# A change to a kernel

A Trainium2 kernel in Tile for eight cores. Each change is traced through the code before it is run; then its result is given, and at the end why.

## The inputs

From the reference program:

~~~python
kernel_name = 'mk_adaln_d1_jaxref_r4_8fd093'
~~~

The reference program's inputs, by name, type and shape, before any split over the cores:

~~~text
L0_attn_x: bfloat16 [4, 2048, 256]
L0_attn_Wq_down: bfloat16 [256, 1024]
L0_attn_Wk_down: bfloat16 [256, 1024]
L0_attn_Wv_down: bfloat16 [256, 1024]
L0_attn_Wq_up_c: bfloat16 [64, 8]
L0_attn_Wq_up_e: bfloat16 [64, 8]
L0_attn_Wk_up_c: bfloat16 [64, 8]
L0_attn_Wk_up_e: bfloat16 [64, 8]
L0_attn_Wv_up: bfloat16 [64, 16]
L0_attn_Wc: bfloat16 [256, 256]
L0_ffn_gate_w: bfloat16 [12, 256]
L0_ffn_expert_bias: bfloat16 [12]
L0_ffn_w1: bfloat16 [8, 512, 256]
L0_ffn_w2: bfloat16 [8, 256, 512]
L0_c: bfloat16 [4, 256]
L0_wmod: bfloat16 [256, 1536]
~~~

## The kernel

This version passes the check below. Parts that the changes do not touch are left out, as marked.

~~~python
import contextlib
import numpy as np
import ml_dtypes
import concourse.bass as bass
import concourse.tile as tile
from concourse import mybir
F32 = mybir.dt.float32
BF = mybir.dt.bfloat16
F16 = mybir.dt.float16
I32 = mybir.dt.int32
ACT = mybir.ActivationFunctionType
ALU = mybir.AluOpType
AX = mybir.AxisListType
PS = bass.MemoryType.PSUM
SHIFT = 45.0
NSUB = 32
# ... lines 17 to 23 stand in the diff
    return {
        "L0_attn_x": (("core_a", "core_b"), None, None),
        "L0_c": (("core_a", "core_b"), None),
        "L0_ffn_w1": (e8, None, None),
        "L0_ffn_w2": (e8, None, None),
    }
def _tables():
    bf = ml_dtypes.bfloat16
    inv = (1.0 / 10000.0 ** (np.arange(0, 8, 2, dtype=np.float32) / 8)).astype(np.float32)
    fr = np.arange(2048, dtype=np.float32)[:, None] * inv[None, :]
# ... lines 34 to 55 left out
    tri = np.zeros((128, NSUB), np.float32)
    tri[:NSUB] = np.where(np.arange(NSUB)[None, :] <= np.arange(NSUB)[:, None], 0.0, -1e30)
    onec = np.zeros((128, 1), np.float32)
    onec[24::32] = 1.0
    rep = lambda a: np.tile(a, (1, 4, 1)).astype(np.float16)
    eye = np.eye(128, dtype=np.float32)
    return dict(tk=rep(tk), cq=rep(cq), sq=rep(sq), mask=mask.astype(bf), tri=tri, onec=onec,
                idb=eye.astype(bf), idh=eye.astype(np.float16))
def kernel(tc, ins, outs):
    nc = tc.nc
    out = outs[0]
    T = _tables()
# ... lines 68 to 83 stand in the diff
        xw = xin.rearrange("(w i two) c -> two i w c", two=2, i=64)
        X = cp.tile([128, 16, 256], BF, name="X")
        def load_x(a, b):
            nc.sync.dma_start(out=X[0:64, a:b, :], in_=xw[bass.ds(par, 1), :, a:b, :].squeeze(0))
# ... lines 88 to 115 stand in the diff
        mask = cp.tile([128, 64], BF, name="mask")
        tri = cp.tile([128, NSUB], F32, name="tri")
# ... lines 118 to 130 stand in the diff
        nc.sync.dma_start(out=w2n[:], in_=ins["L0_ffn_w2"][0].rearrange("(b p) f -> p b f", p=128))
        nc.sync.dma_start(out=wmod[:, :, 512:1536], in_=wmv[:, :, 512:1536])
        load_x(8, 16)
        load_tab(tk, "tk", 1024, 2048)
        load_tab(cq, "cq", 512, 1024)
        load_tab(sq, "sq", 512, 1024)
        XO = cp.tile([128, 8, 256], BF, name="XO")
        nc.sync.dma_start(out=XO[:], in_=xin.rearrange("(j r two) c -> two r j c", two=2, r=128)[bass.ds(par, 1)].squeeze(0))
        wc = cp.tile([128, 2, 256], BF, name="wc")
        nc.sync.dma_start(out=wc[:], in_=ins[NP + "Wc"].rearrange("(h p) l -> p h l", p=128))
        gw = cp.tile([12, 256], BF, name="gw")
        nc.sync.dma_start(out=gw[:], in_=ins["L0_ffn_gate_w"][:, :])
        eb = cp.tile([128, 12], BF, name="eb")
        nc.sync.dma_start(out=eb[:], in_=ins["L0_ffn_expert_bias"][:].partition_broadcast(128))
        bd = {}
        spec = {"ka": (32, [(0, "k_up_c", 0), (8, "k_up_e", 0), (16, "k_up_e", 1)]),
                "qa": (32, [(0, "q_up_c", 0), (8, "q_up_e", 0), (16, "q_up_e", 0)]),
                "qb": (32, [(8, "q_up_e", 1), (16, "q_up_e", 1)]),
                "v": (16, [(0, "v_up", 0)])}
# ... lines 150 to 169 stand in the diff
                    s = wu[src]
                    o = bd[vn][sl, hh * width + off:hh * width + off + s.shape[1]]
                    if not rot:
                        POOL.tensor_copy(out=o, in_=s[sl, :])
                    else:
                        ov = o.rearrange("p (i two) -> p i two", two=2)
# ... lines 176 to 181 stand in the diff
        sc = cp.tile([128, 2], BF, name="sc")
        DVE.tensor_scalar(out=sc[:], in0=th0[:], scalar1=0.5, scalar2=None, op0=ALU.mult)
        modc = cp.tile([128, 4, 2], F32, name="modc")
        def mod_cols(ks, ms):
            ps = mm_ps()
            for k, m in zip(ks, ms):
                for h in range(2):
                    for kk in range(2):
                        PE.matmul(ps[:, 2 * k + h:2 * k + h + 1], wmod[:, kk, m * 256 + h * 128:m * 256 + h * 128 + 128], sc[:, kk:kk + 1], start=kk == 0, stop=kk == 1)
            k0 = ks[0]
            DVE.tensor_scalar(out=modc[:, k0, :], in0=ps[:, 2 * k0:2 * k0 + 2], scalar1=0.0, scalar2=None, op0=ALU.add)
            DVE.tensor_scalar(out=modc[:, k0 + 1, :], in0=ps[:, 2 * k0 + 2:2 * k0 + 4], scalar1=1.0, scalar2=None, op0=ALU.add)
        def rsqrt(dst, src, n, eng=None):
            eng = eng or DVE
            v = wp.tile([128, n], F32, name=f"rs_v{n}")
            eng.tensor_scalar(out=v[:], in0=src, scalar1=1e-5, scalar2=None, op0=ALU.add)
            y = wp.tile([128, n], I32, name=f"rs_y{n}")
            eng.tensor_scalar(out=y[:], in0=v[:].bitcast(I32), scalar1=1, scalar2=None, op0=ALU.arith_shift_right)
# ... lines 200 to 209 stand in the diff
            n = b - a
            st = wp.tile([128, n, 6], F32, name=f"st{n}")
# ... lines 212 to 234 stand in the diff
            dT[n] = prp.tile([128, 8, 256], F16, name="wdT" + n)
            ps = big_ps(BF)
            for b in range(8):
                for h in range(2):
                    PE.transpose(ps[:, b * 256 + h * 128:b * 256 + h * 128 + 128], wd[n][:, h, b * 128:b * 128 + 128], idb[:])
            for i in range(2):
                eng_copy(out=dT[n][:, 4 * i:4 * i + 4, :].rearrange("p a b -> p (a b)"), in_=ps[:, 1024 * i:1024 * i + 1024])
        weff = {}
        def fold_m(vn, n, eng_copy):
            width = spec[vn][0]
            weff[vn] = cp.tile([128, 2, 16 * width], F16, name="weff" + vn)
            ps = big_ps()
            for h in range(2):
                for b in range(8):
                    PE.matmul(ps[:, 512 * h + b * 2 * width:512 * h + (b + 1) * 2 * width], dT[n][:, b, h * 128:h * 128 + 128], bd[vn][:], start=True, stop=True)
            eng_copy(out=weff[vn][:], in_=ps[:].rearrange("p (h n) -> p h n", h=2)[:, :, 0:16 * width])
        act_copy = lambda out, in_: ACTE.copy(out, in_)
        dve_copy = lambda out, in_: DVE.tensor_copy(out=out, in_=in_)
        kT = [cp.tile([128, 16, 128], F16, name=f"kT{g}") for g in range(4)]
        qT = [cp.tile([128, 1024], F16, name=f"qT{g}") for g in range(4)]
        def k_proj(g, a, b):
            n = 128 * (b - a)
            ps = mm_ps()
            for h in range(2):
                PE.matmul(ps[:, 0:n], weff["ka"][:, h, g * 128:g * 128 + 128], hT[:, h, a:b, :], start=h == 0, stop=h == 1)
            DVE.scalar_tensor_tensor(out=kT[g][:, a:b, :].rearrange("p a b -> p (a b)"), in0=ps[:, 0:n], scalar=onec[:], in1=tk[:, 128 * a:128 * b], op0=ALU.add, op1=ALU.mult)
        def v_proj(w2):
            ps = mm_ps()
            for w in range(2):
                for h in range(2):
                    PE.matmul(ps[:, w * 256:w * 256 + 256], hT[:, h, 2 * w2 + w, :], weff["v"][:, h, :], start=h == 0, stop=h == 1)
            ACTE.copy(V[:, 2 * w2:2 * w2 + 2, :, 0:16], ps[:].rearrange("p (w h d) -> p w h d", w=2, h=16))
        def kblk_fill(g):
            for e in range(4):
                DVE.tensor_copy(out=kblk[g][32 * e:32 * e + 32, NSUB * e:NSUB * e + NSUB], in_=kT[g][32 * e:32 * e + 32, 0, 0:NSUB])
        mzi = [0]
# ... lines 271 to 291 stand in the diff
            mx = wp.tile([128, 4, 4], F32, name="mx")
            src = ps[:, 0:nj * 4 * NSUB].rearrange("p (j h k) -> p j h k", j=nj, h=4)
# ... lines 294 to 314 stand in the diff
                for hf, z in enumerate(zt_):
                    for e in range(4):
                        a = q0 + 256 * hf
                        nc.sync.dma_start(out=z[32 * e:32 * e + 32, e, :], in_=qT[g][32 * e:32 * e + 32, a:a + 256])
        zmap = {}
        ZB = {(0, 1): (0, 1), (0, 2): (2, 3), (0, 3): (4, 5)}
        for g in range(4):
            ZB[512, g] = (g,)
            ZB[768, g] = ((4 + g) % 6,)
# ... lines 324 to 383 stand in the diff
                for kk in range(2):
                    PE.matmul(ps[:, 0:256], scb[:, kk, :], wmod[:, kk, m * 256:m * 256 + 256], start=kk == 0, stop=kk == 1)
                s = wp.tile([128, 256], F32, name="gsg", bufs=1)
                g = cp.tile([128, 256], F32, name=nm)
                a = wp.tile([128, 256], F32, name="gab", bufs=1)
                DVE.tensor_scalar(out=s[:], in0=ps[:, 0:256], scalar1=0.0, scalar2=2.0, op0=ALU.is_ge, op1=ALU.mult)
                DVE.tensor_scalar(out=g[:], in0=ps[:, 0:256], scalar1=-1.0, scalar2=None, op0=ALU.mult)
# ... lines 391 to 398 stand in the diff
            POOL.memset(dg[:], 0.0)
# ... lines 400 to 410 stand in the diff
                PE.transpose(ps[:, h * 16:h * 16 + 12], gw[:, h * 128:h * 128 + 128], idb[0:12, 0:12])
# ... lines 412 to 441 stand in the diff
            segs = []
            for kb in range((q0 + w) // 64):
                s = max(q0, 64 * kb)
                segs.append((kb, s, q0 + w - s))
            full = [s for s in segs if s[0] * 64 < q0]
            diag = [s for s in segs if s[0] * 64 >= q0]
            bins = []
            for s in sorted(full, key=lambda t: -t[2]) + sorted(diag, key=lambda t: -t[2]):
                for b in bins:
                    if sum(t[2] for t in b) + s[2] <= 512:
                        b.append(s)
                        break
                else:
                    bins.append([s])
            return bins
        units = []
        for c in range(len(CH)):
# ... lines 459 to 496 left out
        def emit_pv(u):
            c, g = u["c"], u["g"]
            Q0, W = CH[c]
            nj = W // 128
            if u["first"]:
                acc = accs[0] = aps.tile([128, 4, 4, 17], F32, name="acc")
                n = nj * 68
                PE.matmul(acc[:].rearrange("p a b c -> p (a b c)")[:, 0:n], zer[:, 0:128], zer[:, 0:n], start=True, stop=False, skip_group_check=True)
# ... lines 505 to 507 left out
            for kb, q0, w in u["segs"]:
                q = q0 - Q0
                e0 = q + w
                while q < e0:
                    n = 128 - q % 128
                    for e in range(2):
                        hd = 2 * u["pr"] + e
                        oo = o + q - (q0 - Q0)
                        PE.matmul(acc[q % 128:q % 128 + n, q // 128, hd, :], P[:, e, oo:oo + n], V[:, kb, 4 * g + hd, :],
                                  start=False, stop=False, skip_group_check=True)
                    q += n
                o += w
            if u["last"]:
                rc = wp.tile([128, 4, 4, 1], F32, name="rc")
# ... lines 522 to 545 stand in the diff
                    for h in range(2):
# ... lines 547 to 575 stand in the diff
                    PE.matmul(ps[:, j * 12:j * 12 + 12], h2T[:, h, j * 128:j * 128 + 128], cst["gwT"][:, h, :], start=h == 0, stop=h == 1)
            sh = [128, nj, 12]
            lg = fp.tile([128, 4, 12], F32, name="lg")[:, 0:nj]
            DVE.tensor_tensor(out=lg, in0=ps[:, 0:12 * nj].rearrange("p (a b) -> p a b", a=nj), in1=eb[:].unsqueeze(1).to_broadcast(sh), op=ALU.add)
            t8 = fp.tile([128, 4, 8], F32, name="t8")
            for j in range(nj):
                DVE.max(out=t8[:, j, :], in_=lg[:, j, :])
            gv = fp.tile([128, 4, 12], F32, name="gv")[:, 0:nj]
# ... lines 584 to 601 stand in the diff
            cur = {}
            def second(e, j2):
                n2 = min(2, nj)
                ps = mm_ps()
                for jj in range(n2):
                    j = 2 * j2 + jj
                    if e == 8:
                        for h in range(2):
                            PE.matmul(ps[:, jj * 256:jj * 256 + 256], h2T[:, h, j * 128:j * 128 + 128], cst["dg"][:, h, :], start=h == 0, stop=h == 1)
                    else:
                        for b in range(4):
                            PE.matmul(ps[:, jj * 256:jj * 256 + 256], hid[e][:, b, j * 128:j * 128 + 128], w2T[:, e, b, :], start=b == 0, stop=b == 3)
                for jj in range(n2):
# ... lines 615 to 652 stand in the diff
            every = gp.tile([128, 8, n * 256], BF, name=f"every{n}")
            with tc.collective(replica_groups=[list(range(8))], shared_outs=[every[:]], sems=1) as cc:
                (recv,) = cc.sems
                inc = cc.remote_dma_broadcast_einops(every[:], R[:, a:a + n].rearrange("p a b -> p (a b)"), remote_sem=recv, repeat="R p f -> S p R f")
                cc.wait_inc(recv, inc, acquire=[every[:]])
            def flush():
                for s in range(8):
                    ov = out[s // 2].rearrange("(j r two) c -> two r j c", two=2, r=128)
                    eng = nc.sync if (c < 3 or s % 2 == 0) else ACTE
                    eng.dma_start(out=ov[s % 2, :, J + a:J + a + n, :], in_=every[:, s, :].rearrange("p (j d) -> p j d", j=n))
            flushes.append((now[0] + 16, flush))
        gathers = []
        def poll(force=False):
            while flushes and (force or flushes[0][0] <= now[0]):
                flushes.pop(0)[1]()
                if gathers and not flushes:
                    gather(*gathers.pop(0))
            if gathers and not flushes:
                gather(*gathers.pop(0))
                if force:
# ... lines 673 to 739 stand in the diff
~~~

## The check

Each version is built for the chip and then run in the instruction-level simulator with its race detector on. The run must end, and the outputs must be finite and agree with the reference within bounds. A version can fail by a data race, a semaphore race, a deadlock, NaN or inf, wrong values, a read of memory that it has not written, or a refusal by the build. The simulator fills memory that was never written with NaN and refuses most reads of bytes that still belong to an earlier tile. Tile gives a tile its slot at its first write; tiles of one tag take their slots in the order in which the code first writes them, while other ready work may be reordered; a deadlock over slots is found when the kernel is built.

## Change 1, to the kernel above

~~~diff
--- before.py
+++ after.py
@@ -17,7 +17,7 @@
 NP = "L0_attn_"
 CH = [(0, 512), (512, 256), (768, 128), (896, 128)]
 LAG = 3
-B_PE, B_DVE = 520.0, 850.0
+BUDGET = [430.0, 680.0, 650.0, 600.0]
 GAP = "gap"
 def input_shard_spec():
     e8 = ("core_a", "core_b", "hbm")
@@ -68,16 +68,25 @@
     dram = {k: nc.inline_tensor(v, name="tab_" + k) for k, v in T.items()}
     par = nc.sync.snap(nc.sync.partition_id() % 2)
     PE, DVE, ACTE, POOL = nc.tensor, nc.vector, nc.scalar, nc.gpsimd
-    with contextlib.ExitStack() as es:
+    with contextlib.ExitStack() as es, contextlib.ExitStack() as es2:
         cp = es.enter_context(tc.tile_pool(name="const", bufs=1))
         wp = es.enter_context(tc.tile_pool(name="work", bufs=2))
         pp = es.enter_context(tc.tile_pool(name="pt", bufs=LAG + 2))
         sps = es.enter_context(tc.tile_pool(name="sps", bufs=2, space=PS))
         aps = es.enter_context(tc.tile_pool(name="aps", bufs=1, space=PS))
-        mps = es.enter_context(tc.tile_pool(name="mps", bufs=3, space=PS))
+        mps = es.enter_context(tc.tile_pool(name="mps", bufs=1, space=PS))
         es.enter_context(tc.manual_schedule())
+        rot = {"i": 0, "f": 0, "ffn": False}
+        def bank(i, dt):
+            return mps.tile([128, 512 if dt == F32 else 1024], dt, name=f"b{i}")
         def mm_ps(dt=F32):
-            return mps.tile([128, 512 if dt == F32 else 1024], dt, name="mm")
+            if rot["ffn"]:
+                return bank(2, dt)
+            rot["i"] += 1
+            return bank(rot["i"] % 3, dt)
+        def f1_ps():
+            rot["f"] += 1
+            return bank(rot["f"] % 2, F32)
         def big_ps(dt=F32):
             return sps.tile([128, 1024 if dt == F32 else 2048], dt, name="s")
         xin = ins[NP + "x"][0]
@@ -88,28 +97,33 @@
             nc.sync.dma_start(out=X[64:128, a:b, :], in_=xw[bass.ds(1 - par, 1), :, a:b, :].squeeze(0))
         pro = contextlib.ExitStack()
         prp = pro.enter_context(tc.tile_pool(name="pro", bufs=1))
+        load_x(0, 4)
+        load_x(4, 8)
         cT = cp.tile([128, 2], BF, name="cT")
         ACTE.dma_start(out=cT[:], in_=ins["L0_c"].rearrange("o (h p) -> p (o h)", p=128), allow_slow_non_contiguous=True)
         idb = cp.tile([128, 128], BF, name="idb")
         ACTE.dma_start(out=idb[:], in_=dram["idb"][:, :])
-        load_x(0, 8)
         wu = {}
-        for n in ("k_up_c", "k_up_e", "q_up_c", "q_up_e", "v_up"):
-            d = 16 if n == "v_up" else 8
-            wu[n] = prp.tile([128, d], BF, name="wu" + n)
-            POOL.dma_start(out=wu[n][0:64, :], in_=ins[f"{NP}W{n}"][:, :])
-            POOL.dma_start(out=wu[n][64:128, :], in_=ins[f"{NP}W{n}"][:, :])
         wd = {}
         wmod = cp.tile([128, 2, 1536], BF, name="wmod")
         wmv = ins["L0_wmod"].rearrange("(h p) l -> p h l", p=128)
+        def load_wu(n, eng):
+            d = 16 if n == "v_up" else 8
+            wu[n] = prp.tile([128, d], BF, name="wu" + n)
+            eng.dma_start(out=wu[n][0:64, :], in_=ins[f"{NP}W{n}"][:, :])
+            eng.dma_start(out=wu[n][64:128, :], in_=ins[f"{NP}W{n}"][:, :])
         def load_wd(n):
             wd[n] = prp.tile([128, 2, 1024], BF, name="wd" + n)
-            ACTE.dma_start(out=wd[n][:], in_=ins[f"{NP}W{n}_down"].rearrange("(h p) l -> p h l", p=128))
+            nc.sync.dma_start(out=wd[n][:], in_=ins[f"{NP}W{n}_down"].rearrange("(h p) l -> p h l", p=128))
+        load_wu("k_up_c", POOL)
+        load_wu("k_up_e", POOL)
+        load_wu("q_up_c", POOL)
+        load_wu("q_up_e", POOL)
         load_wd("k")
-        ACTE.dma_start(out=wmod[:, :, 0:512], in_=wmv[:, :, 0:512])
         load_wd("q")
+        nc.sync.dma_start(out=wmod[:, :, 0:512], in_=wmv[:, :, 0:512])
         idh = cp.tile([128, 128], F16, name="idh")
-        ACTE.dma_start(out=idh[:], in_=dram["idh"][:, :])
+        nc.sync.dma_start(out=idh[:], in_=dram["idh"][:, :])
         tk = cp.tile([128, 2048], F16, name="tk")
         cq = cp.tile([128, 1024], F16, name="cq")
         sq = cp.tile([128, 1024], F16, name="sq")
@@ -118,13 +132,14 @@
         onec = cp.tile([128, 1], F32, name="onec")
         def load_tab(t, n, a, b):
             nc.sync.dma_start(out=t[:, a:b], in_=dram[n][bass.ds(par, 1), :, a:b].squeeze(0))
+        nc.sync.dma_start(out=onec[:], in_=dram["onec"][:, :])
         load_tab(tk, "tk", 0, 1024)
+        load_wd("v")
+        load_wu("v_up", nc.sync)
         load_tab(cq, "cq", 0, 512)
         load_tab(sq, "sq", 0, 512)
         nc.sync.dma_start(out=tri[:], in_=dram["tri"][:, :])
-        nc.sync.dma_start(out=onec[:], in_=dram["onec"][:, :])
         load_tab(mask, "mask", 0, 64)
-        load_wd("v")
         w1n = prp.tile([128, 4, 256], BF, name="w1n")
         nc.sync.dma_start(out=w1n[:], in_=ins["L0_ffn_w1"][0].rearrange("(b p) c -> p b c", p=128))
         w2n = prp.tile([128, 2, 512], BF, name="w2n")
@@ -150,20 +165,8 @@
         for vn, (width, _) in spec.items():
             bd[vn] = prp.tile([128, 2 * width], F16, name="bd" + vn)
             POOL.memset(bd[vn][:], 0.0)
-        kblk = [cp.tile([128, 4 * NSUB], F16, name=f"kblk{g}") for g in range(4)]
-        for g in range(4):
-            POOL.memset(kblk[g][:], 0.0)
-        mzs = [cp.tile([128, 4, 128], F16, name=f"mz{i}") for i in range(2)]
-        for m in mzs:
-            POOL.memset(m[:], 0.0)
-        Z = [cp.tile([128, 4, 256], F16, name=f"Z{i}") for i in range(6)]
-        for z in Z:
-            POOL.memset(z[:], 0.0)
-        zer = cp.tile([128, 272], BF, name="zer")
-        POOL.memset(zer[:], 0.0)
-        V = cp.tile([128, 16, 16, 17], BF, name="V")
-        POOL.memset(V[:, :, :, 16:17], 1.0)
-        for vn, (width, parts) in spec.items():
+        def bd_fill(vn):
+            width, parts = spec[vn]
             for hh in range(2):
                 sl = slice(64 * hh, 64 * hh + 64)
                 for (off, src, rot) in parts:
@@ -176,6 +179,22 @@
                         sv = s[sl, :].rearrange("p (i two) -> p i two", two=2)
                         POOL.tensor_scalar(out=ov[:, :, 0], in0=sv[:, :, 1], scalar1=-1.0, scalar2=None, op0=ALU.mult)
                         POOL.tensor_copy(out=ov[:, :, 1], in_=sv[:, :, 0])
+        for vn in ("ka", "qa", "qb"):
+            bd_fill(vn)
+        kblk = [cp.tile([128, 4 * NSUB], F16, name=f"kblk{g}") for g in range(4)]
+        for g in range(4):
+            POOL.memset(kblk[g][:], 0.0)
+        mzs = [cp.tile([128, 4, 128], F16, name=f"mz{i}") for i in range(2)]
+        for m in mzs:
+            POOL.memset(m[:], 0.0)
+        Z = [cp.tile([128, 4, 256], F16, name=f"Z{i}") for i in range(6)]
+        bd_fill("v")
+        zer = cp.tile([128, 272], BF, name="zer")
+        POOL.memset(zer[:], 0.0)
+        V = cp.tile([128, 16, 16, 17], BF, name="V")
+        POOL.memset(V[:, :, :, 16:17], 1.0)
+        for z in Z:
+            POOL.memset(z[:], 0.0)
         th0 = wp.tile([128, 2], F32, name="th0")
         ACTE.activation(th0[:], cT[:], ACT.Tanh, scale=0.5)
         DVE.scalar_tensor_tensor(out=th0[:], in0=th0[:], scalar=1.0, in1=cT[:], op0=ALU.add, op1=ALU.mult)
@@ -200,10 +219,10 @@
             eng.tensor_scalar(out=y[:], in0=y[:], scalar1=-1.0, scalar2=float(0x5F3759DF), op0=ALU.mult, op1=ALU.add)
             yf = y[:].bitcast(F32)
             t = wp.tile([128, n], F32, name=f"rs_t{n}")
-            for it in range(3):
+            for it in range(2):
                 eng.tensor_tensor(out=t[:], in0=yf, in1=yf, op=ALU.mult)
                 eng.scalar_tensor_tensor(out=t[:], in0=t[:], scalar=-0.5, in1=v[:], op0=ALU.mult, op1=ALU.mult)
-                eng.scalar_tensor_tensor(out=dst if it == 2 else yf, in0=t[:], scalar=1.5, in1=yf, op0=ALU.add, op1=ALU.mult)
+                eng.scalar_tensor_tensor(out=dst if it == 1 else yf, in0=t[:], scalar=1.5, in1=yf, op0=ALU.add, op1=ALU.mult)
         hT = cp.tile([128, 2, 16, 128], F16, name="hT")
         lnt = {}
         def ln_stats(a, b):
@@ -212,23 +231,25 @@
             mv = wp.tile([128, n, 2], F32, name=f"mv{n}")
             for w in range(n):
                 DVE.bn_stats(out=st[:, w, :], in_=X[:, a + w, :])
+            for w in range(n):
                 DVE.bn_aggr(out=mv[:, w, :], in_=st[:, w, :])
             rstd = wp.tile([128, n], F32, name=f"rstd{n}")
             rsqrt(rstd[:], mv[:, :, 1], n)
-            nmr = wp.tile([128, n], F32, name=f"nmr{n}")
-            DVE.scalar_tensor_tensor(out=nmr[:], in0=mv[:, :, 0], scalar=-1.0, in1=rstd[:], op0=ALU.mult, op1=ALU.mult)
             for w in range(n):
-                lnt[a + w] = (rstd[:, w:w + 1], nmr[:, w:w + 1])
+                lnt[a + w] = (mv[:, w, 0:1], rstd[:, w:w + 1])
         zt = {}
         def ln_z(i):
             z = wp.tile([128, 256], F16, name="z", bufs=8)
-            ACTE.activation(z[:], X[:, i, :], ACT.Identity, bias=lnt[i][1], scale=lnt[i][0])
+            DVE.tensor_scalar(out=z[:], in0=X[:, i, :], scalar1=lnt[i][0], scalar2=lnt[i][1], op0=ALU.subtract, op1=ALU.mult)
             zt[i] = z
         def ln_t(a, ps):
             for w in range(4):
                 for h in range(2):
                     PE.transpose(ps[:, h * 512 + w * 128:h * 512 + w * 128 + 128], zt[a + w][:, h * 128:h * 128 + 128], idh[:])
-        def ln_h(a, h, ps):
+        def ln_h(a, h, ps, dve=False):
+            if dve:
+                DVE.tensor_scalar(out=hT[:, h, a:a + 4, :].rearrange("p a b -> p (a b)"), in0=ps[:, h * 512:h * 512 + 512], scalar1=modc[:, 1, h:h + 1], scalar2=modc[:, 0, h:h + 1], op0=ALU.mult, op1=ALU.add)
+                return
             ACTE.activation(hT[:, h, a:a + 4, :].rearrange("p a b -> p (a b)"), ps[:, h * 512:h * 512 + 512], ACT.Identity, bias=modc[:, 0, h:h + 1], scale=modc[:, 1, h:h + 1])
         dT = {}
         def fold_t(n, eng_copy):
@@ -271,21 +292,22 @@
         def q_steps(g, q0, w):
             cs = slice(q0, q0 + w)
             nj = w // 128
+            yield (1.03 * w, "m")
             pa = mm_ps()
             for h in range(2):
                 PE.matmul(pa[:, 0:w], weff["qa"][:, h, g * 128:g * 128 + 128], hT[:, h, q0 // 64:(q0 + w) // 64, 0:64], start=h == 0, stop=h == 1)
             ta = wp.tile([128, 512], F16, name="ta")
             DVE.tensor_tensor(out=ta[:, 0:w], in0=pa[:, 0:w], in1=cq[:, cs], op=ALU.mult)
-            yield (.84 * w, 1.2 * w)
+            yield (1.03 * w, "m")
             pb = mm_ps()
             for h in range(2):
                 PE.matmul(pb[:, 0:w], weff["qb"][:, h, g * 128:g * 128 + 128], hT[:, h, q0 // 64:(q0 + w) // 64, 0:64], start=h == 0, stop=h == 1)
             tb = wp.tile([128, 512], F16, name="tb")
             DVE.tensor_tensor(out=tb[:, 0:w], in0=pb[:, 0:w], in1=sq[:, cs], op=ALU.mult)
-            yield (.84 * w, 1.2 * w)
             DVE.tensor_tensor(out=qT[g][:, cs], in0=ta[:, 0:w], in1=tb[:, 0:w], op=ALU.add)
-            yield (0, .65 * w)
-            yield GAP
+            yield GAP
+            yield GAP
+            yield (60 * nj, "m")
             ps = mm_ps()
             for j in range(nj):
                 PE.matmul(ps[:, j * 4 * NSUB:(j + 1) * 4 * NSUB], qT[g][:, q0 + 128 * j:q0 + 128 * j + 128], kblk[g][:], start=True, stop=True)
@@ -294,21 +316,20 @@
             if q0 == 0:
                 tm = wp.tile([128, 4, NSUB], F32, name="tm")
                 DVE.tensor_tensor(out=tm[:], in0=src[:, 0], in1=tri[:].unsqueeze(1).to_broadcast([128, 4, NSUB]), op=ALU.add)
+                DVE.tensor_reduce(out=mx[:, 1:nj, :], in_=src[:, 1:nj], axis=AX.X, op=ALU.max)
                 DVE.tensor_reduce(out=mx[:, 0, :], in_=tm[:], axis=AX.X, op=ALU.max)
-                DVE.tensor_reduce(out=mx[:, 1:nj, :], in_=src[:, 1:nj], axis=AX.X, op=ALU.max)
             else:
                 DVE.tensor_reduce(out=mx[:, 0:nj, :], in_=src, axis=AX.X, op=ALU.max)
             mz = mzs[mzi[0] % 2]
             mzi[0] += 1
             DVE.tensor_scalar(out=mz[:, 0:nj, :].rearrange("p j (h r) -> p j h r", r=32)[:, :, :, 24], in0=mx[:, 0:nj, :], scalar1=SHIFT, scalar2=-1.0, op0=ALU.add, op1=ALU.mult)
-            yield (60 * nj, 200 + 1.2 * w)
-            yield GAP
-            yield GAP
+            yield GAP
+            yield GAP
+            yield (60 * nj, "m")
             psr = mm_ps()
             for j in range(nj):
                 PE.matmul(psr[:, j * 128:j * 128 + 128], mz[:, j, :], idh[:], start=True, stop=True)
             DVE.tensor_tensor(out=qT[g][:, cs], in0=qT[g][:, cs], in1=psr[:, 0:w], op=ALU.add)
-            yield (60 * nj, 1.2 * w)
             if (q0, g) != (0, 0):
                 zt_ = [Z[i] for i in ZB[q0, g]]
                 zmap[q0, g] = zt_
@@ -324,60 +345,63 @@
         def prep(g, ka, kb, q0, w):
             for a in range(ka, kb, 4):
                 b = min(a + 4, kb)
+                yield (131 * (b - a), "m")
                 k_proj(g, a, b)
-                yield (107 * (b - a), 150 * (b - a))
                 if a == 0:
                     kblk_fill(g)
-                    yield (0, 280)
             yield from q_steps(g, q0, w)
-            yield GAP
         def drain(gen):
             for _ in gen:
                 pass
         fold_t("k", act_copy)
+        fold_m("ka", "k", act_copy)
+        fold_t("q", act_copy)
+        fold_m("qa", "q", act_copy)
+        fold_m("qb", "q", act_copy)
+        ln_stats(0, 8)
         mod_cols((0, 1), (0, 1))
-        ln_stats(0, 8)
-        fold_t("q", act_copy)
         for i in range(8):
             ln_z(i)
-        ps4 = {}
+        fold_t("v", act_copy)
         for a in (0, 4):
-            ps4[a] = mm_ps(F16)
-            ln_t(a, ps4[a])
-            for h in range(2):
-                ln_h(a, h, ps4[a])
-        fold_m("ka", "k", dve_copy)
-        fold_m("qa", "q", dve_copy)
-        fold_m("qb", "q", act_copy)
+            ps = mm_ps(F16)
+            ln_t(a, ps)
+            for h in range(2):
+                ln_h(a, h, ps, h == 1)
+        fold_m("v", "v", act_copy)
         drain(prep(0, 0, 8, 0, 512))
-        fold_t("v", act_copy)
-        fold_m("v", "v", act_copy)
         for w2 in range(4):
             v_proj(w2)
         WO = prp.tile([128, 2048], BF, name="WO")
-        ps = big_ps(BF)
-        for h in range(2):
-            for b in range(4):
-                PE.transpose(ps[:, h * 512 + b * 128:h * 512 + b * 128 + 128], w1n[:, b, h * 128:h * 128 + 128], idb[:])
-        for b in range(4):
-            for h in range(2):
-                PE.transpose(ps[:, 1024 + b * 256 + h * 128:1024 + b * 256 + h * 128 + 128], w2n[:, h, b * 128:b * 128 + 128], idb[:])
         WT = cp.tile([128, 8, 2048], BF, name="WT")
-        ACTE.copy(WO[:, 0:1024], ps[:, 0:1024])
-        DVE.tensor_copy(out=WO[:, 1024:2048], in_=ps[:, 1024:2048])
-        with tc.collective(replica_groups=[list(range(8))], shared_outs=[WT[:]], sems=1) as cc:
-            (recv,) = cc.sems
-            inc = cc.remote_dma_broadcast_einops(WT[:], WO[:], remote_sem=recv, repeat="R p f -> S p R f")
-            cc.wait_inc(recv, inc, acquire=[WT[:]])
         w1T = WT[:, :, 0:1024].rearrange("p e (h f) -> p e h f", h=2)
         w2T = WT[:, :, 1024:2048].rearrange("p e (b d) -> p e b d", b=4)
+        def expert_t():
+            yield (550, "m")
+            ps = mm_ps(BF)
+            for h in range(2):
+                for b in range(4):
+                    PE.transpose(ps[:, h * 512 + b * 128:h * 512 + b * 128 + 128], w1n[:, b, h * 128:h * 128 + 128], idb[:])
+            DVE.tensor_copy(out=WO[:, 0:1024], in_=ps[:])
+            yield GAP
+            yield (550, "m")
+            ps = mm_ps(BF)
+            for b in range(4):
+                for h in range(2):
+                    PE.transpose(ps[:, b * 256 + h * 128:b * 256 + h * 128 + 128], w2n[:, h, b * 128:b * 128 + 128], idb[:])
+            DVE.tensor_copy(out=WO[:, 1024:2048], in_=ps[:])
+            with tc.collective(replica_groups=[list(range(8))], shared_outs=[WT[:]], sems=1) as cc:
+                (recv,) = cc.sems
+                inc = cc.remote_dma_broadcast_einops(WT[:], WO[:], remote_sem=recv, repeat="R p f -> S p R f")
+                cc.wait_inc(recv, inc, acquire=[WT[:]])
+            pro.close()
         cst = {}
         def consts():
+            yield (250, "m")
             scb = cp.tile([128, 2, 128], BF, name="scb")
             for h in range(2):
                 DVE.tensor_copy(out=scb[:, h, :], in_=sc[:, h:h + 1].to_broadcast([128, 128]))
             mod_cols((2, 3), (3, 4))
-            yield (250, 400)
             yield GAP
             def gate_bc(m, nm):
                 ps = mm_ps()
@@ -391,8 +415,8 @@
                 DVE.scalar_tensor_tensor(out=a[:], in0=ps[:, 0:256], scalar=0.25, in1=g[:], op0=ALU.max, op1=ALU.max)
                 DVE.scalar_tensor_tensor(out=g[:], in0=s[:], scalar=-1.0, in1=a[:], op0=ALU.add, op1=ALU.mult)
                 cst[nm] = g
+            yield (270, "m")
             gate_bc(5, "gb")
-            yield (220, 1200)
             gbh = cp.tile([128, 256], BF, name="gbh")
             POOL.tensor_scalar(out=gbh[:], in0=cst["gb"][:], scalar1=0.5, scalar2=None, op0=ALU.mult)
             dg = cp.tile([128, 2, 256], F16, name="dg")
@@ -400,11 +424,14 @@
             for h in range(2):
                 POOL.tensor_tensor(out=dg[:, h, 128 * h:128 * h + 128], in0=idh[:], in1=cst["gb"][:, 128 * h:128 * h + 128], op=ALU.mult)
             cst["dg"] = dg
+            yield GAP
+            yield (270, "m")
             gate_bc(2, "ga")
-            yield (220, 1200)
             wcg = cp.tile([128, 2, 256], F16, name="wcg")
             POOL.tensor_tensor(out=wcg[:], in0=wc[:], in1=cst["ga"][:].unsqueeze(1).to_broadcast([128, 2, 256]), op=ALU.mult)
             cst["wcg"] = wcg
+            yield GAP
+            yield (100, "m")
             gwT = cp.tile([128, 2, 12], F16, name="gwT")
             ps = mm_ps(BF)
             for h in range(2):
@@ -412,30 +439,29 @@
             DVE.tensor_copy(out=gwT[:], in_=ps[:, 0:32].rearrange("p (h d) -> p h d", h=2)[:, :, 0:12])
             cst["gwT"] = gwT
             cst["gbh"] = gbh
-            yield (120, 100)
         def scale_w2():
             for e in range(8):
                 POOL.tensor_tensor(out=w2T[:, e], in0=w2T[:, e], in1=cst["gbh"][:].unsqueeze(1).to_broadcast([128, 4, 256]), op=ALU.mult)
-                yield (0, 0)
+                yield GAP
         def ln_late(a):
+            yield (300, "")
             ln_stats(a, a + 4)
-            yield (0, 2600)
+            yield GAP
             yield GAP
             for i in range(4):
+                yield (100, "")
                 ln_z(a + i)
-                yield (100, 0)
-            yield GAP
+            yield GAP
+            yield (600, "m")
             ps = mm_ps(F16)
             ln_t(a, ps)
-            yield (600, 0)
-            yield GAP
-            for h in range(2):
-                ln_h(a, h, ps)
-                yield (300, 0)
+            for h in range(2):
+                ln_h(a, h, ps, h == 1)
+            yield GAP
         def v_late(a, b):
             for w2 in range(a // 2, b // 2):
+                yield (530, "m")
                 v_proj(w2)
-                yield (430, 0)
         y = cp.tile([128, 8, 256], F16, name="y")
         def bins_of(c):
             q0, w = CH[c]
@@ -522,24 +548,27 @@
                 DVE.reciprocal(rc[:, 0:nj], acc[:, 0:nj, :, 16:17])
                 DVE.tensor_tensor(out=y[:, Q0 // 128:Q0 // 128 + nj, 64 * g:64 * g + 64].rearrange("p j (h d) -> p j h d", h=4), in0=acc[:, 0:nj, :, 0:16],
                                   in1=rc[:, 0:nj].to_broadcast([128, nj, 4, 16]), op=ALU.mult)
-        def ffn(c):
+        ff = {}
+        def pre(c):
             q0, w = CH[c]
             nj = w // 128
             J = q0 // 128
-            x1 = fp.tile([128, 4, 256], F32, name="x1")[:, 0:nj]
+            rot["ffn"] = True
+            x1 = fp.tile([128, 4, 256], F32, name="x1", bufs=2)[:, 0:nj]
             yT = fp.tile([128, 2, 512], F16, name="yT")[:, :, 0:w]
+            yield (120 * nj, "m")
             ps = mm_ps(F16)
             for j in range(nj):
                 for h in range(2):
                     PE.transpose(ps[:, h * 512 + j * 128:h * 512 + j * 128 + 128], y[:, J + j, h * 128:h * 128 + 128], idh[:])
             DVE.tensor_copy(out=yT, in_=ps[:].rearrange("p (h n) -> p h n", h=2)[:, :, 0:w])
-            yield (120 * nj, 270 * nj)
             yield GAP
             yield GAP
             st = fp.tile([128, 4, 6], F32, name="st2")
             mv = fp.tile([128, 4, 2], F32, name="mv2")
+            n2 = min(2, nj)
             for j2 in range((nj + 1) // 2):
-                n2 = min(2, nj)
+                yield (270 * n2, "m")
                 ps = mm_ps()
                 for jj in range(n2):
                     j = 2 * j2 + jj
@@ -547,29 +576,35 @@
                         PE.matmul(ps[:, jj * 256:jj * 256 + 256], yT[:, h, j * 128:j * 128 + 128], cst["wcg"][:, h, :], start=h == 0, stop=h == 1)
                 DVE.tensor_tensor(out=x1[:, 2 * j2:2 * j2 + n2, :], in0=ps[:, 0:256 * n2].rearrange("p (a b) -> p a b", a=n2), in1=XO[:, J + 2 * j2:J + 2 * j2 + n2, :], op=ALU.add)
                 for jj in range(n2):
-                    j = 2 * j2 + jj
-                    DVE.bn_stats(out=st[:, j, :], in_=x1[:, j, :])
-                    DVE.bn_aggr(out=mv[:, j, :], in_=st[:, j, :])
-                yield (220 * n2, 700 * n2)
+                    DVE.bn_stats(out=st[:, 2 * j2 + jj, :], in_=x1[:, 2 * j2 + jj, :])
+            yield GAP
+            for j in range(nj):
+                DVE.bn_aggr(out=mv[:, j, :], in_=st[:, j, :])
             rstd = fp.tile([128, 4], F32, name="rstd2")
             rsqrt(rstd[:, 0:nj], mv[:, 0:nj, 1], nj)
-            yield (0, 1200)
+            yield GAP
             z2 = fp.tile([128, 4, 256], F16, name="z2")
             for j in range(nj):
+                yield (0, "")
                 DVE.tensor_scalar(out=z2[:, j, :], in0=x1[:, j, :], scalar1=mv[:, j, 0:1], scalar2=rstd[:, j:j + 1], op0=ALU.subtract, op1=ALU.mult)
-                yield (0, 280)
-            yield GAP
-            yield GAP
-            h2T = fp.tile([128, 2, 512], F16, name="h2T")
+                if j % 2:
+                    yield GAP
+            yield GAP
+            h2T = fp.tile([128, 2, 512], F16, name="h2T", bufs=2)
+            yield (120 * nj, "m")
             ps = mm_ps(F16)
             for j in range(nj):
                 for h in range(2):
                     PE.transpose(ps[:, h * 512 + j * 128:h * 512 + j * 128 + 128], z2[:, j, h * 128:h * 128 + 128], idh[:])
             for h in range(2):
                 DVE.tensor_scalar(out=h2T[:, h, 0:w], in0=ps[:, h * 512:h * 512 + w], scalar1=modc[:, 3, h:h + 1], scalar2=modc[:, 2, h:h + 1], op0=ALU.mult, op1=ALU.add)
-                yield (120 * nj / 2, 100 + 1.1 * w)
-            yield GAP
-            yield GAP
+            yield GAP
+            yield GAP
+            gt = fp.tile([128, 4, 12], F32, name="gt", bufs=2)[:, 0:nj]
+            wz = fp.tile([128, 4], F32, name="wz", bufs=2)
+            R = fp.tile([128, 4, 256], BF, name="R", bufs=2)[:, 0:nj]
+            ff[c] = (x1, h2T, gt, wz, R)
+            yield (60 * nj, "m")
             ps = mm_ps()
             for j in range(nj):
                 for h in range(2):
@@ -584,18 +619,23 @@
             mk = fp.tile([128, 4, 12], F32, name="mk")[:, 0:nj]
             DVE.tensor_tensor(out=gv, in0=lg, in1=t8[:, 0:nj, 0:1].to_broadcast(sh), op=ALU.subtract)
             DVE.tensor_tensor(out=mk, in0=lg, in1=t8[:, 0:nj, 1:2].to_broadcast(sh), op=ALU.is_ge)
+            ff["pre"] = c
+            yield GAP
+            yield GAP
             ACTE.activation(gv, gv, ACT.Exp)
-            yield (60 * nj, 700)
-            gt = fp.tile([128, 4, 12], F32, name="gt")[:, 0:nj]
-            wz = fp.tile([128, 4], F32, name="wz")
-            def gates():
-                DVE.tensor_tensor(out=gv, in0=gv, in1=mk, op=ALU.mult)
-                sm = fp.tile([128, 4], F32, name="sm")[:, 0:nj]
-                DVE.tensor_reduce(out=sm, in_=gv, axis=AX.X, op=ALU.add)
-                DVE.reciprocal(sm, sm)
-                DVE.tensor_tensor(out=gt, in0=gv, in1=sm.unsqueeze(2).to_broadcast(sh), op=ALU.mult)
-                DVE.tensor_reduce(out=wz[:, 0:nj], in_=gt[:, :, 8:12], axis=AX.X, op=ALU.add)
-            R = fp.tile([128, 4, 256], BF, name="R", bufs=2)[:, 0:nj]
+            yield GAP
+            DVE.tensor_tensor(out=gv, in0=gv, in1=mk, op=ALU.mult)
+            sm = fp.tile([128, 4], F32, name="sm")[:, 0:nj]
+            DVE.tensor_reduce(out=sm, in_=gv, axis=AX.X, op=ALU.add)
+            DVE.reciprocal(sm, sm)
+            DVE.tensor_tensor(out=gt, in0=gv, in1=sm.unsqueeze(2).to_broadcast(sh), op=ALU.mult)
+            DVE.tensor_reduce(out=wz[:, 0:nj], in_=gt[:, :, 8:12], axis=AX.X, op=ALU.add)
+            ff["gate"] = c
+        def main(c):
+            q0, w = CH[c]
+            nj = w // 128
+            J = q0 // 128
+            x1, h2T, gt, wz, R = ff[c]
             nb = 512 // w
             steps = [(e, b0) for e in range(8) for b0 in range(0, 4, nb)]
             hid = {}
@@ -615,38 +655,45 @@
                     j = 2 * j2 + jj
                     g = wz[:, j:j + 1] if e == 8 else gt[:, j, e:e + 1]
                     DVE.scalar_tensor_tensor(out=R[:, j, :] if e == 7 else x1[:, j, :], in0=ps[:, jj * 256:jj * 256 + 256], scalar=g, in1=x1[:, j, :], op0=ALU.mult, op1=ALU.add)
-                return (n2 * (430 if e < 8 else 215), n2 * 330)
             def act_half(k):
                 e, b0, ps = cur.pop(k)
                 t = fp.tile([128, 512], F16, name="tht", bufs=3)
                 ACTE.activation(t[:], ps[:], ACT.Tanh, scale=0.5)
                 DVE.scalar_tensor_tensor(out=hid[e][:, b0:b0 + nb, :].rearrange("p b n -> p (b n)"), in0=t[:], scalar=1.0, in1=ps[:], op0=ALU.add, op1=ALU.mult)
-            todo = []
+            todo = [(8, j2) for j2 in range((nj + 1) // 2)]
+            n2 = min(2, nj)
             for k, (e, b0) in enumerate(steps):
+                if b0 == 0 and e >= 3:
+                    while any(t[0] == 8 or t[0] <= e - 3 for t in todo):
+                        if ff.get("gate", -1) < c:
+                            yield GAP
+                            continue
+                        t = todo.pop(0)
+                        yield (n2 * (526 if t[0] < 8 else 263), "m")
+                        second(*t)
+                yield (526, "f")
                 if b0 == 0:
-                    hid[e] = fp.tile([128, 2048], F16, name="hid", bufs=3)[:, 0:4 * w].rearrange("p (b n) -> p b n", b=4)
-                ps = mm_ps()
+                    hid[e] = fp.tile([128, 2048], F16, name="hid", bufs=3)[:, 0:4 * w]
+                    hid[e] = hid[e].rearrange("p (b n) -> p b n", b=4)
+                ps = f1_ps()
                 for b in range(nb):
                     for h in range(2):
                         PE.matmul(ps[:, b * w:b * w + w], w1T[:, e, h, (b0 + b) * 128:(b0 + b) * 128 + 128], h2T[:, h, 0:w], start=h == 0, stop=h == 1)
                 cur[k] = (e, b0, ps)
                 if k >= 1:
                     act_half(k - 1)
-                yield (450, 610)
-                if k == 1:
-                    gates()
-                    todo += [(8, j2) for j2 in range((nj + 1) // 2)]
-                if k >= 1 and steps[k - 1][1] + nb == 4:
-                    todo += [(steps[k - 1][0], j2) for j2 in range((nj + 1) // 2)]
-                    if w == 512 or k < 3:
-                        continue
-                if todo:
-                    yield second(*todo.pop(0))
+                if k >= 2 and steps[k - 2][1] + nb == 4:
+                    todo += [(steps[k - 2][0], j2) for j2 in range((nj + 1) // 2)]
+                if todo and k >= 2 and ff.get("gate", -1) >= c:
+                    t = todo.pop(0)
+                    yield (n2 * (526 if t[0] < 8 else 263), "m")
+                    second(*t)
             act_half(len(steps) - 1)
-            todo += [(7, j2) for j2 in range((nj + 1) // 2)]
-            yield (0, 610)
+            yield GAP
+            todo += [(e, j2) for e in (range(6, 8) if nb == 4 else (7,)) for j2 in range((nj + 1) // 2)]
             for t in todo:
-                yield second(*t)
+                yield (n2 * 526, "m")
+                second(*t)
             for a in range(0, nj, 2):
                 gathers.append((c, R, J, a, min(2, nj)))
         def gather(c, R, J, a, n):
@@ -673,67 +720,96 @@
                     poll(True)
         flushes = []
         now = [0]
-        pro.close()
-        fp = es.enter_context(tc.tile_pool(name="ffn", bufs=1))
-        gp = es.enter_context(tc.tile_pool(name="gat", bufs=1))
+        fpool = {}
+        class Lazy:
+            def __init__(self, n):
+                self.n = n
+            def tile(self, *a, **k):
+                if self.n not in fpool:
+                    fpool[self.n] = es2.enter_context(tc.tile_pool(name=self.n, bufs=1))
+                return fpool[self.n].tile(*a, **k)
+        fp, gp = Lazy("ffn"), Lazy("gat")
         def chain(*gens):
             for gn in gens:
                 yield from gn
         S0 = start
         NU = len(units)
+        at = lambda n: (lambda i: i >= n)
+        D = 4
         jobs = [
-            ("p01", lambda: prep(1, 0, 8, 0, 512), 0, S0[0, 1]),
-            ("p02", lambda: prep(2, 0, 8, 0, 512), 0, S0[0, 2]),
-            ("p03", lambda: prep(3, 0, 8, 0, 512), 0, S0[0, 3]),
-            ("ln8", lambda: chain(ln_late(8), v_late(8, 12)), 6, S0[1, 0] - 6),
-            ("p10", lambda: prep(0, 8, 12, 512, 256), 6, S0[1, 0]),
-            ("cst", lambda: chain(consts(), scale_w2()), 8, S0[1, 0]),
-            ("p11", lambda: prep(1, 8, 12, 512, 256), 6, S0[1, 1]),
-            ("p12", lambda: prep(2, 8, 12, 512, 256), 6, S0[1, 2]),
-            ("p13", lambda: prep(3, 8, 12, 512, 256), 6, S0[1, 3]),
-            ("ln12", lambda: chain(ln_late(12), v_late(12, 16)), 6, S0[2, 0] - 6),
-            ("p20", lambda: prep(0, 12, 16, 768, 256), 6, S0[2, 0]),
-            ("p21", lambda: prep(1, 12, 16, 768, 256), 6, S0[2, 1]),
-            ("p22", lambda: prep(2, 12, 16, 768, 256), 6, S0[2, 2]),
-            ("p23", lambda: prep(3, 12, 16, 768, 256), 6, S0[2, 3]),
+            [lambda: prep(1, 0, 8, 0, 512), at(0), S0[0, 1] - D],
+            [expert_t, at(2), S0[0, 2]],
+            [lambda: prep(2, 0, 8, 0, 512), at(0), S0[0, 2] - D],
+            [lambda: prep(3, 0, 8, 0, 512), at(0), S0[0, 3] - D],
+            [lambda: ln_late(8), at(6), S0[1, 0] - 8],
+            [lambda: prep(0, 8, 12, 512, 256), at(6), S0[1, 0] - D],
+            [lambda: v_late(8, 12), at(6), S0[1, 0]],
+            [lambda: chain(consts(), scale_w2()), at(8), S0[1, 1]],
+            [lambda: prep(1, 8, 12, 512, 256), at(6), S0[1, 1] - D],
+            [lambda: prep(2, 8, 12, 512, 256), at(6), S0[1, 2] - D],
+            [lambda: prep(3, 8, 12, 512, 256), at(6), S0[1, 3] - D],
+            [lambda: ln_late(12), at(6), S0[2, 0] - 8],
+            [lambda: prep(0, 12, 16, 768, 256), at(6), S0[2, 0] - D],
+            [lambda: v_late(12, 16), at(6), S0[2, 0]],
+            [lambda: prep(1, 12, 16, 768, 256), at(6), S0[2, 1] - D],
+            [lambda: prep(2, 12, 16, 768, 256), at(6), S0[2, 2] - D],
+            [lambda: prep(3, 12, 16, 768, 256), at(6), S0[2, 3] - D],
         ]
-        fj = [("f%d" % c, (lambda c=c: ffn(c)), S0[c + 1, 0] + LAG + 2, NU + 9) for c in range(3)]
-        streams = [[list(j) + [None] for j in jobs], [list(j) + [None] for j in fj]]
-        def step(stream):
-            if not stream:
-                return None
-            j = stream[0]
-            if j[4] is None:
-                j[4] = j[1]()
-            try:
-                return next(j[4])
-            except StopIteration:
-                stream.pop(0)
-                return (0, 0)
+        pres = [[(lambda c=c: pre(c)), at(S0[c + 1, 0] + LAG + 1), NU + 99] for c in range(3)]
+        mains = [[(lambda c=c: main(c)), (lambda i, c=c: ff.get("pre", -1) >= c), NU + 99] for c in range(3)]
+        streams = [mains, pres, jobs]
+        used = [0]
+        def peek(st, i):
+            while st:
+                j = st[0]
+                if len(j) == 3:
+                    if not j[1](i):
+                        return None
+                    j.append(j[0]())
+                    j.append(next(j[3], None))
+                if j[4] is not None:
+                    return j[4]
+                st.pop(0)
+            return None
+        def grant(st):
+            j = st[0]
+            j[4] = next(j[3], None)
+        credit = 0.0
         for i in range(NU + LAG):
             now[0] = i
             if i < NU:
                 for st_ in streams:
-                    while st_ and st_[0][3] <= i:
-                        step(st_)
+                    while st_ and st_[0][2] <= i:
+                        if peek(st_, 10 ** 6) is not None:
+                            grant(st_)
                 emit_s(units[i])
             if 1 <= i <= NU:
                 emit_mask(units[i - 1])
             if i >= LAG:
                 emit_pv(units[i - LAG])
-            pe = dve = 0.0
+            b = BUDGET[units[min(i, NU - 1)]["c"]]
+            credit = min(credit + b, 1.5 * b)
+            m, lim = 0, (1 if rot["ffn"] else 2)
             for st_ in streams:
-                while st_ and st_[0][2] <= i and pe < B_PE and dve < B_DVE:
-                    r = step(st_)
+                while credit > 0:
+                    r = peek(st_, i)
+                    if r is None:
+                        break
                     if r == GAP:
+                        grant(st_)
                         break
-                    if r:
-                        pe += r[0]
-                        dve += r[1]
+                    if r[1] == "m":
+                        if m >= lim:
+                            break
+                        m += 1
+                    credit -= r[0]
+                    grant(st_)
             poll()
-        for st_ in streams:
-            while st_:
-                step(st_)
+        while any(streams):
+            for st_ in streams:
+                if peek(st_, 10 ** 6) is not None:
+                    grant(st_)
         poll(True)
-        drain(ffn(3))
+        drain(pre(3))
+        drain(main(3))
         poll(True)
~~~

### Trace

1. Hunks in order.
 - `BUDGET` replaces `B_PE, B_DVE`.
 - `es2` is added; `mps` goes to `bufs=1` with tags `b0`, `b1`, `b2`; `mm_ps` rotates three tags, or uses `b2` alone once `rot["ffn"]` is set; `f1_ps` rotates `b0`/`b1`.
 - Loads are reordered: X in two pieces, `load_wu`, `load_wd` on sync, `onec` earlier.
 - `bd_fill` becomes a function, and the memsets move.
 - `rsqrt` runs two iterations.
 - `ln_stats`/`ln_z` use mean and rstd on DVE; `ln_h` gains a DVE form.
 - `q_steps`, `prep`, the prologue order, `expert_t`, `consts` and `ln_late` now yield before their work.
 - `ffn` is split into `pre` and `main`, with `ff`, and `bufs=2` on x1, h2T, gt, wz.
 - `Lazy` pools open on first use; jobs, deadlines and the scheduler loop are new.

2. PSUM space. `sps` holds a [128,1024] F32 tile of 4 KiB, two banks, times two, so 4 banks. `aps` holds 4*4*17*4 = 1088 bytes, one bank. `mps` had 3 banks and now has three tags of one bank each. The total stays 8.

3. Name `rot`. The outer `rot = {...}` is a dict in `kernel`. The old loop `for (off, src, rot) in parts` ran at kernel level and would have rebound it. It now stands inside `bd_fill`, so `rot` is local there. `mm_ps`, `f1_ps` and `pre` only subscript the dict. In `bd_fill`, `width` is local, and `spec`, `wu`, `bd` are closures defined earlier. The shadowing is closed by the function scope.

4. First writes before reads. `bd_fill("ka")` reads `wu["k_up_c"]` and `wu["k_up_e"]`, loaded from POOL. `bd_fill("v")` reads `wu["v_up"]`, loaded by `load_wu("v_up", nc.sync)` in the earlier hunk. `wd["v"]` is loaded before `fold_t("v")`. `tri` and `mask` are tiles declared before their loads, and `onec` is created on the line before `load_tab`. All bytes have writers.

5. Bank rotation in the prologue. `mod_cols` takes index 1 and consumes it at once. The LN loop takes 2, then 0, each read by `ln_h` before the next. `ln_z` uses 8 bufs of `z`, with 8 tiles allocated before `ln_t(0)`; the ninth first write comes in `ln_late` after the eight were transposed. `ln_late(8)` makes 4 tiles, transposed inside the same job, and `ln_late(12)` follows in the same FIFO stream. `lnt` refers to slices of `mv` and `rstd` in `wp` with bufs=2: `ln_stats(0,8)` has n=8, and the late ones n=4 twice. Tags for n=4 are `mv4`, `rstd4`, with two slots. `pre` also calls `rsqrt` with n=nj, sharing `rs_v4`, and those are consumed immediately. This holds.

6. `ln_h` in DVE form has two scalars, `modc[:,1,h]` as multiplier and `modc[:,0,h]` as addend, both F32. It matches ACT's scale and bias. `ln_z` computes (x-mean)*rstd, equal to the former x*rstd+nmr. The input is bf16, with scalar1 and scalar2 both F32, as the pair must share a dtype. `rsqrt` with two Newton steps leaves an error near 5e-6, far below bf16; `it == 1` writes `dst`. Values agree.

7. `expert_t` writes WO from two 1024-wide bf16 tiles: w1n gives h*512+b*128 over 1024 columns; w2n gives b*256+h*128. The layout matches the old one with its offset of 1024. `pro.close()` now runs inside the generator, releasing `prp`. Are other `prp` users done by then? dT, bd, wu, wd and the folds all run in the prologue; WO is read by the broadcast issued just before. `xin` XO comes from `cp`. So later pools may reuse `prp` bytes, ordered by Tile's release dependencies.

8. Pool stacking. `Lazy` opens `ffn` at the first `fp.tile`, in `pre(0)`. Must `pro.close()` come earlier? `expert_t` has deadline `S0[0,2]`, and `pre(0)` is admitted at `S0[1,0]+LAG+1`, later. The forced loop grants once per overdue stream per `while` and peels until the head's deadline exceeds i, so `expert_t` finishes by `S0[0,2]`. `pro` was entered after `es`'s pools and closed while it is the newest, since `ffn` is not yet open. `gat` opens at the first `gather`, after `ffn`. `es2` was entered second in the `with`, so it closes first, before `es`. The LIFO order holds.

9. Does the job order block a stream? `prep(1)` precedes `expert_t`, deadline `S0[0,1]-D`. The forced loop checks only the head `st_[0][2] <= i`, but a head with a later deadline can hide a job with an earlier one. `expert_t` at `S0[0,2]` sits before `prep(2)` with `S0[0,2]-4`. Thus `prep(2)` may finish at `S0[0,2]`, still before `emit_s(units[i])` on that trip. `v_late(8,12)` has deadline `S0[1,0]`, ahead of `consts` at `S0[1,1]`, which precedes `prep(1,8,12)` at `S0[1,1]-4`; the latter is forced by `S0[1,1]` at worst, before `emit_s`. `ln_late(12)` at `S0[2,0]-8` follows. All jobs for a unit end before its emission.

10. `peek` inside the forced loop. When the head is exhausted, `peek` pops and instantiates the next with i=10**6, even if its deadline has not come. Instantiation runs `next`, which executes code before the first yield. For jobs, no instruction is emitted before the first yield. `pre` runs `rot["ffn"] = True` and `fp.tile` calls at instantiation; the deadline NU+99 keeps `pre` out of the forced loop. `pre(0)` is peeked normally at `S0[1,0]+4`. At that point jobs still use `mm_ps`, now always `b2`.

11. Tag `b2` in FFN mode. Could a holder of `b2` allocate another before its last read? Each `mm_ps` block writes and reads between yields. In `q_steps` pa is read before the yield, and so on. `consts`' `gate_bc` and `ln_t`/`ln_h` too. `second` likewise. `f1_ps` uses `b0`/`b1`: step k writes matmuls, then `act_half(k-1)` reads the previous; step k+1 takes the slot of k-1, which has been read. Could an `mm_ps` user of `b0`/`b1` be pending? Each completes within its own grant. No slot cycle follows.

12. `main` reads `ff[c]`, admitted on `ff["pre"] >= c`; `ff[c]` is set before `ff["pre"]`. Instantiation runs to its first yield with `cst` untouched. `second(8)` needs the gate; the loop `while any(...)` yields GAP if the gate is not ready. The drain loop alternates streams one grant each, so `pre` advances. With 10**6 and `ff["pre"] >= c` a false condition returns None; `any(streams)` stays true and `pres` progresses. This terminates.

13. Tags across `pre(c+1)` and `main(c)`. x1, h2T, gt, wz, R have two slots. `pre(c+1)` may run during `main(c)`, and even `pre(c+2)`, whose x1 first write needs slot of c. `pre(c+2)` is admitted without waiting for `main(c)`. If its x1 add is emitted before `main(c)`'s last reads, the DVE queue holds a write awaiting a release by instructions later in the same queue: a deadlock. Timing: `pre(1)` at `S0[2,0]+4`, `pre(2)` at `S0[3,0]+4`, `main(0)` started near `S0[1,0]`+. `main` stands first in `streams` and eats credit first. Cost of `main(0)`: 32*526 + 16*1052 + 526 ≈ 34 200, at up to 680 per unit about 50 units; with `lim = 1`, one "m" grant per trip, at least 18.

14. Unit counts for c=1 and c=2. Each bin holds up to 512 columns and two heads (`u["pr"]`). c=1: 8 full segments of 256, 4 bins, plus diagonals 256+192+64, 128: about 6 bins, times 2 pairs times 4 groups = about 44 to 48 units. c=2: 12 segments of 128 = 3 bins plus 128+64 = 1, about 4 bins, 32 units. So `pre(2)` starts roughly 76 to 80 trips after `pre(0)`, against `main(0)`'s roughly 55 to 60 including `pre(0)`'s ten or so trips. `main(0)` then ends before `pre(2)`, by a margin of about 20. In the tail, `pre(3)` is drained after all mains.

15. `scale_w2` must precede `main`'s reads of `w2T`. The consts chain has deadline `S0[1,1]`, after `pre(0)`'s admission at `S0[1,0]+4`, but about 12 units per group put `S0[1,1]` near `S0[1,0]+12`. `wcg` in `pre(0)` is read several GAPs in: `cst["wcg"]` must exist, or KeyError. `consts` is admitted at unit 8 and, behind `prep(0,8,12)`, normally runs well before, since c=0 has about 40 units. `main` begins later than `S0[1,1]` or close to it, and the first `second(0)` later still.

16. Forecast: the riskiest access is the reuse of x1's slot by `pre(2)` against `main(0)`, closed by the unit count of step 14; the unit table itself is among lines left out. No certain fault was found, so a pass is likeliest, with a slot deadlock as the main alternative.

Verdict before the run: it passes the check (chance of passing: 69 in 100).

### Result

The version passed the check.

## Why change 1 passed

A near version deadlocked:

~~~text
concourse.bass_interp.DeadlockException: Deadlock detected!
Tile b1_2161 (needed by I-2162, InstMatmult from kernel.py::673) is waiting for a slot of tag 'b1' (without tag= or offset=, a tile's tag is its name) of pool 'mps' (bufs=1); all of that tag's slots are held by b1_2122.
Tile hid_2121 (needed by I-2151, InstTensorScalarPtr from kernel.py::662) is waiting for a slot of tag 'hid' (without tag= or offset=, a tile's tag is its name) of pool 'ffn' (bufs=3); all of that tag's slots are held by hid_1920, hid_1972, hid_2044.
If the tiles on a line above must be live at the same time, raise bufs= for their tag or give some of them another tag.
[cut]
~~~

From that version to this one:

~~~diff
--- before.py
+++ after.py
@@ -664,4 +664,12 @@
             n2 = min(2, nj)
             for k, (e, b0) in enumerate(steps):
+                if b0 == 0 and e >= 3:
+                    while any(t[0] == 8 or t[0] <= e - 3 for t in todo):
+                        if ff.get("gate", -1) < c:
+                            yield GAP
+                            continue
+                        t = todo.pop(0)
+                        yield (n2 * (526 if t[0] < 8 else 263), "m")
+                        second(*t)
                 yield (526, "f")
                 if b0 == 0:
~~~

The easiest break is the three-slot `hid` tag. `act_half(k - 1)` first writes `hid[e]`. For e >= 3 that write needs the slot of expert e - 3, which is freed only by the PE matmuls in `second`. The kept line is `while any(t[0] == 8 or t[0] <= e - 3 for t in todo):`. It issues those matmuls before the first hidden-layer step of expert e, and yields `GAP` while `ff["gate"]` is late, so that `pre` can advance.

Expert e - 3 is always queued by then. It is appended at k = 4(e-3)+5, 2(e-3)+3 or (e-3)+2, against checks at 4e, 2e and e.

The near version lacks the loop. Its message shows all three `hid` slots held, so I-2151, the DVE write of `hid_2121`, cannot start. That write is also the last reader of `b1_2122`, so `b1_2161` gets no bank and matmul I-2162 blocks PE. The releasing `second` matmuls come later on PE. The backlog likely arose because `main` spends the credit first and starves `pre`'s gate; the message does not say so. The deciding rule, that a slot waits for its holder's readers, comes from the message and the code.

On a chip. No chip run of this version is shown, and a pass in the simulator leaves that open.

The trace in hindsight. The forecast was right, but no step tested the `hid` slots. Step 11 followed `b0`/`b1` and ended "No slot cycle follows" without asking what `act_half` writes; the near version's cycle runs through exactly that write. Step 12 quoted the decisive loop only as a wait for the gate.

Step 13 is false in "32*526 + 16*1052 + 526 ≈ 34 200": expert 8 gives two calls of 2*263, so the last term is 1052 and the sum 34 716, about 51 units at 680.

Steps 14 to 16 rest on the left-out unit table and on an estimated pace. The build and run settle their doubts for this schedule: the `x1` slot between `pre(2)` and `main(0)`, the `cst` keys, and the scaling of `w2T`.

To carry over. When a producer loop under `tc.manual_schedule()` defers its consumers to a queue drained under a budget or a gate, check for every rotating tag, not only the PSUM banks, that the consumers of the slot about to be reused are issued before the instruction that blocks on it.
